# A change to a kernel

A Trainium2 kernel in raw Bass. Each change is traced through the code before it is run; then its result is given, and at the end why.

## The inputs

From the reference program:

~~~python
kernel_name = 'mk_seq_preln_d1_jaxref_r8_e4fd31'
_drawn_inputs = setup_inputs
def setup_inputs(seed: int=0):
    np.random.seed(seed)
    _w = jnp.asarray
    def _L0_attn_setup():
        import jax, jax.numpy as jnp
        import numpy as np
        HIDDEN = 256
        NUM_HEADS = 16
        HEAD_DIM = 128
        WINDOW = 128
        ROPE_THETA = 10000.0
        B, L = (1, 512)
        def _apply_rotary(x, cos, sin):
            d2 = x.shape[-1] // 2
            x1, x2 = (x[..., :d2], x[..., d2:])
            return jnp.concatenate([x1 * cos - x2 * sin, x2 * cos + x1 * sin], axis=-1)
        key = jax.random.key(seed)
        k0, k1, k2, k3, k4 = jax.random.split(key, 5)
        s = 1.0 / np.sqrt(HIDDEN)
        return {'hidden_states': jax.random.normal(k0, (B, L, HIDDEN), dtype=jnp.float32), 'wq': jax.random.normal(k1, (HIDDEN, NUM_HEADS * HEAD_DIM), dtype=jnp.float32) * s, 'wk': jax.random.normal(k2, (HIDDEN, NUM_HEADS * HEAD_DIM), dtype=jnp.float32) * s, 'wv': jax.random.normal(k3, (HIDDEN, NUM_HEADS * HEAD_DIM), dtype=jnp.float32) * s, 'wo': jax.random.normal(k4, (NUM_HEADS * HEAD_DIM, HIDDEN), dtype=jnp.float32) * s}
    _L0_attn_in = _L0_attn_setup()
    def _L0_ffn_setup():
        import jax, jax.numpy as jnp
        import numpy as np
        EPS = 1e-08
        def _bit_quant(w):
            scale = jnp.maximum(jnp.mean(jnp.abs(w)), EPS)
            w_ternary = jnp.clip(jnp.round(w / scale), -1.0, 1.0)
            return w + jax.lax.stop_gradient(w_ternary - w)
        key = jax.random.key(seed)
        k = jax.random.split(key, 5)
        emb, dff = (256, 1024)
        B, S = (4, 256)
        x = jax.random.normal(k[0], (B, S, emb), dtype=jnp.float32)
        w1 = jax.random.normal(k[1], (dff, emb), dtype=jnp.float32) * 0.02
        b1 = jax.random.normal(k[2], (dff,), dtype=jnp.float32) * 0.02
        w2 = jax.random.normal(k[3], (emb, dff), dtype=jnp.float32) * 0.02
        b2 = jax.random.normal(k[4], (emb,), dtype=jnp.float32) * 0.02
        return {'x': x, 'w1': w1, 'b1': b1, 'w2': w2, 'b2': b2}
    _L0_ffn_in = _L0_ffn_setup()
    _d = {'L0_attn_hidden_states': _L0_attn_in['hidden_states'], 'L0_attn_wq': _L0_attn_in['wq'], 'L0_attn_wk': _L0_attn_in['wk'], 'L0_attn_wv': _L0_attn_in['wv'], 'L0_attn_wo': _L0_attn_in['wo'], 'L0_ffn_w1': _L0_ffn_in['w1'], 'L0_ffn_b1': _L0_ffn_in['b1'], 'L0_ffn_w2': _L0_ffn_in['w2'], 'L0_ffn_b2': _L0_ffn_in['b2']}
    _x0 = _d['L0_attn_hidden_states']
    _d['L0_attn_hidden_states'] = jax.random.normal(jax.random.fold_in(jax.random.key(seed), 1), (1, 1024, 256), dtype=_x0.dtype)
    del _x0
    return _d
def setup_inputs(seed=0):
    import zlib
    import numpy as np
    out = dict(_drawn_inputs(seed))
    spreads = {}
    factors = {'L0_ffn_b1': 42.62, 'L0_ffn_b2': 64.0}
    for name, (base, spread) in spreads.items():
        noise = np.random.default_rng([zlib.crc32(name.encode()), seed]).standard_normal(out[name].shape)
        drawn = base * np.exp(spread * noise) if base else spread * noise
        out[name] = jnp.asarray(drawn.astype(out[name].dtype))
    for name, factor in factors.items():
        out[name] = (out[name] * factor).astype(out[name].dtype)
    return out
~~~

## The kernel

This version passes the check below. Parts that the changes do not touch are left out, as marked.

~~~python
from contextlib import ExitStack
import concourse.bass as bass
from concourse import mybir
P = 128
ALU = mybir.AluOpType
ACT = mybir.ActivationFunctionType
AX = mybir.AxisListType
F32 = mybir.dt.float32
F32R = mybir.dt.float32r
BIG = 3.4028234663852886e38
def preln_block_kernel(nc, x, wq, wk, wv, wo, w1t, b1, w2t, b2, cos_t, sin_t, in_prev, mask_t, ident, out):
    T, D = x.shape
    HD = P
    HEADS = wq.shape[1] // HD
    PAIRS = HEADS // 2
    NT = T // P
    KD = D // P
    F = w1t.shape[1]
    NF = F // P
    HALF = T // 2
    SCALE = float(HD) ** -0.5
    EPS_LN = 1e-5
    EPS_Q = 1e-8
    NW = D * F
    CHUNKS = 4 * HEADS
    LAST = 8 * PAIRS - 1
    assert T == 1024 and D == 256 and F == 1024
    with ExitStack() as ctx:
        def sb(name, shape, dt=F32):
            return ctx.enter_context(nc.sbuf_tensor(name, shape, dt))
        def bank(name):
            return ctx.enter_context(nc.psum_tensor(name, [P, 512], F32))
        def sem(name):
            return ctx.enter_context(nc.semaphore(name))
# ... lines 35 to 47 left out
        turn = [sb(f"turn{c}", [P, 512]) for c in range(4)]
        swapped = [sb(f"swapped{c}", [P, 512]) for c in range(4)]
        cos_sb = sb("cos_sb", [P, T])
        sin_sb = sb("sin_sb", [P, T])
        in_prev_sb = sb("in_prev_sb", [P, P], mybir.dt.int32)
        mask_sb = sb("mask_sb", [P, 2, P])
        nothing = sb("nothing", [P, P])
# ... lines 55 to 72 left out
        w1_raw = sb("w1_raw", [P, KD * F])
        w2_raw = sb("w2_raw", [P, NF * D])
        w1_sb = sb("w1_sb", [P, KD, F], F32R)
        w2_sb = sb("w2_sb", [P, NF, D], F32R)
# ... lines 77 to 83 left out
        mean_ones = sb("mean_ones", [P, P])
        abs_sum = sb("abs_sum", [P, 2, 4])
        mean_abs = sb("mean_abs", [P, 2])
        thr = sb("thr", [P, 2, 2])
        gelu_tmp = turn
        final = xnorm
        PR = [bank(f"PR{i}") for i in range(2)]
        SC = [bank(f"SC{i}") for i in range(2)]
        PT = bank("PT")
        OT = bank("OT")
        VO = [bank(f"VO{i}") for i in range(2)]
        x_in = [sem(f"x_in{i}") for i in range(4)]
        tab_in = sem("tab_in")
        mask_in = sem("mask_in")
        ident_in = sem("ident_in")
        bias_in = sem("bias_in")
        w12_in = [sem(f"w{k + 1}_in") for k in range(2)]
# ... lines 101 to 123 left out
        sin_done = sem("sin_done")
        rot_done = sem("rot_done")
# ... lines 126 to 140 left out
        v_copied = sem("v_copied")
        wo_done = sem("wo_done")
        wo_added = sem("wo_added")
        abs_done = sem("abs_done")
        mean_done = sem("mean_done")
        mean_read = sem("mean_read")
        thr_done = sem("thr_done")
        below_done = sem("below_done")
        above_done = sem("above_done")
        tern_done = sem("tern_done")
        h_done = sem("h_done")
        gelu_done = sem("gelu_done")
        ghi_done = sem("ghi_done")
# ... lines 154 to 157 left out
        out_done = sem("out_done")
        def half_of(c):
            return slice((c // 2) * HALF, (c // 2 + 1) * HALF)
        def before(s, d=1):
            return ((s - d) % 8) // 4, (s - d) % 4
# ... lines 163 to 166 left out
        def _(sp):
            xv = x.rearrange("(t p) d -> p t d", p=P)
            ov = out.rearrange("(t p) d -> p t d", p=P)
            def load_head(head, a):
                for w, src in ((0, wq), (1, wk)):
                    s = src.rearrange("(k p) n -> p k n", p=P)
                    sp.dma_start(qk_raw[a][:, w], s[:, :, bass.ds(head * HD, HD)]).then_inc(qk_in[a], 16)
            def load_v(pair):
                s = wv.rearrange("(k p) n -> p k n", p=P)
                sp.dma_start(v_raw[:], s[:, :, bass.ds(pair * 2 * HD, 2 * HD)]).then_inc(v_in, 16)
            def load_o(pair):
                s = wo[bass.ds(pair * 2 * HD, 2 * HD), :].rearrange("(a p) n -> p a n", p=P)
                sp.dma_start(o_raw[:], s).then_inc(o_in, 16)
            def swap(m, c):
                sp.wait_ge(proj_copied, m + 1)
                for to, fr in ((0, HD // 2), (HD // 2, 0)):
                    sp.dma_start(swapped[c][to:to + HD // 2, :],
                                 turn[c][fr:fr + HD // 2, :]).then_inc(swap_in[c], 16)
            def pair_steps(pair, ahead):
                for s in range(8):
                    if not (ahead == 0 and s >= 4):
                        swap(8 * pair + s + 4, s % 4)
                    if s == 2 and ahead == 2:
                        sp.wait_ge(qklo_done, 2 * pair + 3)
                        load_head(2 * pair + 4, 0)
                    if s == 6 and ahead == 2:
                        sp.wait_ge(qklo_done, 2 * pair + 4)
                        load_head(2 * pair + 5, 1)
                    if s == 4 and ahead == 2:
                        sp.wait_ge(vlo_done, pair + 2)
                        load_v(pair + 2)
                    if s == 7 and ahead >= 1:
                        sp.wait_ge(olo_done, pair + 1)
                        load_o(pair + 1)
            for i in range(4):
                sp.dma_start(xres[:, 2 * i:2 * i + 2], xv[:, 2 * i:2 * i + 2]).then_inc(x_in[i], 16)
                if i == 0:
                    sp.dma_start(ident_sb[:], ident).then_inc(ident_in, 16)
                if i == 1:
                    load_head(0, 0)
            load_v(0)
            sp.dma_start(cos_sb[:], cos_t).then_inc(tab_in, 16)
            sp.dma_start(sin_sb[:], sin_t).then_inc(tab_in, 16)
            load_head(1, 1)
            sp.dma_start(in_prev_sb[:], in_prev).then_inc(mask_in, 16)
            sp.dma_start(mask_sb[:].rearrange("p b q -> p (b q)"), mask_t).then_inc(mask_in, 16)
            sp.wait_ge(qklo_done, 1)
            load_head(2, 0)
            swap(0, 0)
            swap(1, 1)
            sp.wait_ge(vlo_done, 1)
            load_v(1)
            load_o(0)
            swap(2, 2)
            swap(3, 3)
            sp.wait_ge(qklo_done, 2)
            load_head(3, 1)
            sp.dma_start(w1_raw[:].rearrange("p (k f) -> p k f", k=KD),
                         w1t.rearrange("(k p) f -> p k f", p=P)).then_inc(w12_in[0], 16)
            sp.dma_start(w2_raw[:].rearrange("p (f n) -> p f n", f=NF),
                         w2t.rearrange("(f p) n -> p f n", p=P)).then_inc(w12_in[1], 16)
            sp.dma_start(b1_sb[:], b1).then_inc(bias_in, 16)
            sp.dma_start(b2_sb[:], b2.rearrange("(a d) -> a d", a=1).broadcast_to([P, D])).then_inc(bias_in, 16)
            pair_steps(0, 2)
            with sp.Fori(1, PAIRS - 2) as pair:
                pair_steps(pair, 2)
            pair_steps(PAIRS - 2, 1)
            pair_steps(PAIRS - 1, 0)
            for c in range(NT // 2):
                sp.wait_ge(fin_done, c + 1)
                sp.dma_start(ov[:, 2 * c:2 * c + 2], final[:, 2 * c:2 * c + 2]).then_inc(out_done, 16)
            sp.wait_ge(out_done, 16 * (NT // 2))
        @block.tensor
        def _(pe):
            mm = nc.tensor.matmul
            def transpose_x(ln, half):
                banks = (SC, PR)[ln]
                for kd in range(KD):
                    if half == 1:
                        pe.wait_ge(xt_lo_done, ln * 4 + kd + 1)
                    if kd == 0:
                        pe.wait_ge(xn_ready, ln * NT + half * 4 + 4)
                    for t in range(4):
                        last = nc.tensor.transpose(banks[kd][:, t * P:(t + 1) * P],
                                                   xnorm[:, half * 4 + t, kd * P:(kd + 1) * P], ident_sb[:])
                    last.then_inc(xt_ready, 1)
            def project(head, a, c, m):
                if c == 0:
                    pe.wait_ge(qklo_done, head + 1)
                if not (isinstance(m, int) and m < 2):
                    pe.wait_ge(proj_copied, m - 1)
                n = 0
                for kd in range(KD):
                    for wt, xt in ((qk_lo[a], xT_hi), (qk_hi[a], xT_lo), (qk_hi[a], xT_hi)):
                        last = mm(PR[c % 2][:], wt[:, c % 2, kd], xt[:, kd, half_of(c)],
                                  start=(n == 0), stop=(n == 3 * KD - 1))
                        n += 1
                last.then_inc(proj_done, 1)
            def project_v(pair, c, v):
                if c == 0:
                    pe.wait_ge(vlo_done, pair + 1)
                if c >= 2:
                    pe.wait_ge(v_copied, v - 1)
                elif not (isinstance(v, int) and v < 8):
                    pe.wait_ge(wo_added, v - 5)
                if isinstance(v, int) and v == 4:
                    pe.wait_ge(mean_read, 2)
                for i in range(2):
                    t = 2 * c + i
                    n = 0
# ... lines 277 to 298 left out
            def transpose_probs(n, j):
                pe.wait_ge(scaled, n + 1)
                if not (isinstance(n, int) and n == 0):
                    pe.wait_ge(pt_masked, n)
                for i in range(2):
                    last = nc.tensor.transpose(PT[:, i * P:(i + 1) * P], probs[j % 2][:, i], ident_sb[:])
                last.then_inc(pt_done, 1)
            def weigh_v(n, pair, a, j):
                pe.wait_ge(pt_masked, n + 1)
                pe.wait_ge(v_copied, 4 * pair + j + 1)
                if not (isinstance(n, int) and n == 0):
                    pe.wait_ge(otlo_done, n)
                for i in range(2):
                    t = 2 * j + i
                    b0 = 1 if t == 0 else 0
                    for b in range(b0, 2):
                        last = mm(OT[:, i * P:(i + 1) * P], v_sb[:, t - 1 + b, a * HD:(a + 1) * HD],
                                  probsT[:, i, b], start=(b == b0), stop=(b == 1))
                last.then_inc(pv_done, 1)
            def project_out(pair, c, w, last_pair=False):
                if c == 0:
                    pe.wait_ge(olo_done, pair + 1)
                pe.wait_ge(otlo_done, 8 * pair + 5 + c)
                if c >= 2 or last_pair:
                    pe.wait_ge(wo_added, w - 1)
                else:
                    pe.wait_ge(v_copied, w + 7)
                for i in range(2):
                    t = 2 * c + i
# ... lines 328 to 332 left out
                            n += 1
                last.then_inc(wo_done, 1)
            def means_of_abs():
                pe.wait_ge(abs_done, 2)
                pe.wait_ge(v_copied, 3)
                mm(VO[0][:, 0:8], mean_ones[:], abs_sum[:].rearrange("p k i -> p (k i)"),
                   start=True, stop=True).then_inc(mean_done, 1)
            def pair_steps(pair, first, last):
                for s in range(8):
                    n = 8 * pair + s
                    a, j = s // 4, s % 4
                    pa, pj = before(s)
                    if not (first and s == 0):
                        transpose_probs(n - 1, pj)
                    scores(n, 2 * pair + a, a, j)
                    if 1 <= s <= 4 and not first:
                        project_out(pair - 1, s - 1, 4 * pair - 5 + s)
                    if s == 0:
                        project_v(pair, 3, 4 * pair + 3)
                    if s >= 5 and not last:
                        project_v(pair + 1, s - 5, 4 * pair + s - 1)
                    if not (last and s >= 4):
                        project(2 * pair + a + 1, 1 - a, j, n + 4)
                    if not (first and s == 0):
                        weigh_v(n - 1, pair if s > 0 else pair - 1, pa, pj)
                    if s == 4 and first:
                        means_of_abs()
                    if s == 7 and last:
                        project_out(pair, 0, 4 * pair, True)
            pe.wait_ge(ident_in, 16)
            transpose_x(0, 0)
            pe.wait_ge(xt_lo_done, 2)
# ... lines 365 to 367 left out
            project_v(0, 0, 0)
            project_v(0, 1, 1)
            pe.wait_ge(xt_lo_done, 4)
            project_v(0, 2, 2)
            project(0, 0, 2, 2)
            project(0, 0, 3, 3)
            pair_steps(0, True, False)
            with pe.Fori(1, PAIRS - 1) as pair:
                pair_steps(pair, False, False)
            pair_steps(PAIRS - 1, False, True)
            transpose_probs(LAST, 3)
            project_out(PAIRS - 1, 1, 4 * PAIRS - 3, True)
            weigh_v(LAST, PAIRS - 1, 1, 3)
            project_out(PAIRS - 1, 2, 4 * PAIRS - 2)
            transpose_x(1, 0)
            project_out(PAIRS - 1, 3, 4 * PAIRS - 1)
            hb = [SC[0], SC[1], VO[0], VO[1]]
            pe.wait_ge(tern_done, 2)
            for half in range(2):
                pe.wait_ge(xt_lo_done, 4 + 2 * half + 2)
                for f in range(NF):
                    k = half * NF + f
                    if k >= 4:
                        pe.wait_ge(gelu_done, k - 3)
                    for kd in range(KD):
                        for p_, xt in enumerate((xT_lo, xT_hi)):
                            last = mm(hb[k % 4][:], w1_sb[:, kd, f * P:(f + 1) * P],
                                      xt[:, kd, half * HALF:(half + 1) * HALF],
                                      start=(kd == 0 and p_ == 0), stop=(kd == KD - 1 and p_ == 1))
                    last.then_inc(h_done, 1)
                    if k == 1:
                        transpose_x(1, 1)
            yb = [OT, PT, PR[0], PR[1]]
            for c in range(NT // 2):
                pe.wait_ge(glo_done[0], (c // 2 + 1) * (NF - NF // 4))
                pe.wait_ge(glo_done[1], (c // 2 + 1) * (NF // 4))
                for i in range(2):
                    t = 2 * c + i
# ... lines 406 to 411 left out
        def _(act):
            copy = nc.scalar.copy
            def xt_hi(ln, half):
                banks = (SC, PR)[ln]
                for kd in range(KD):
                    act.wait_ge(xt_ready, ln * 4 + half * 2 + kd + 1)
                    copy(xT_hi[:, kd, half * HALF:(half + 1) * HALF], banks[kd][:]).then_inc(xt_hi_done, 1)
            def qkhi(a, loads, head, reused):
                act.wait_ge(qk_in[a], 32 * loads)
                if reused:
                    act.wait_ge(proj_done, 4 * (head - 1))
                copy(qk_hi[a][:], qk_raw[a][:]).then_inc(qkhi_done, 1)
            def vhi(pair, reused):
                act.wait_ge(v_in, 16 * (pair + 1))
                if reused:
                    act.wait_ge(v_done, 4 * pair)
                copy(v_hi[:], v_raw[:]).then_inc(vhi_done, 1)
# ... lines 429 to 433 left out
            def copy_proj(c, m):
                act.wait_ge(proj_done, m + 1)
                if not (isinstance(m, int) and m < 4):
                    act.wait_ge(rotlo_done, m - 3)
                copy(turn[c][:], PR[c % 2][:]).then_inc(proj_copied, 1)
            def rothi(a, c, m):
                act.wait_ge(rot_done, m + 1)
                copy(rot_hi(a, c % 2)[:, half_of(c)], turn[c][:]).then_inc(rothi_done, 1)
# ... lines 442 to 453 left out
            def copy_v(c, v):
                act.wait_ge(v_done, v + 1)
                copy(v_sb[:, 2 * c:2 * c + 2], VO[c % 2][:].rearrange("p (t n) -> p t n", t=2)).then_inc(v_copied, 1)
            def ot_hi(n, a, j):
                act.wait_ge(pv_done, n + 1)
                copy(oT_hi(a)[:, 2 * j * P:(2 * j + 2) * P], OT[:, 0:256]).then_inc(othi_done, 1)
            def abs_sums(k):
                act.wait_ge(w12_in[k], 16)
                raw = (w1_raw, w2_raw)[k]
                dest = (w1_sb, w2_sb)[k][:].rearrange("p a b -> p (a b)")
                for i in range(4):
                    cs = slice(i * NW // P // 4, (i + 1) * NW // P // 4)
                    last = nc.scalar.activation(dest[:, cs], raw[:, cs], ACT.Abs, accum_out=abs_sum[:, k, i:i + 1])
                last.then_inc(abs_done, 1)
            def pair_steps(pair, first, last):
                for s in range(8):
                    n = 8 * pair + s
# ... lines 471 to 492 left out
                        vhi(pair + 1, True)
                    if s == (4 if last else 6):
                        ohi(pair, not first)
                    if s in (2, 3) and first:
                        abs_sums(s - 2)
            nc.scalar.preload_act_table(ACT.Exp)
            qkhi(0, 1, 0, False)
            xt_hi(0, 0)
            vhi(0, False)
            copy_proj(0, 0)
            copy_proj(1, 1)
            xt_hi(0, 1)
            qkhi(1, 1, 1, False)
            copy_v(0, 0)
            copy_v(1, 1)
            copy_v(2, 2)
            copy_proj(2, 2)
            rothi(0, 0, 0)
            copy_proj(3, 3)
            rothi(0, 1, 1)
            pair_steps(0, True, False)
            with act.Fori(1, PAIRS - 1) as pair:
                pair_steps(pair, False, False)
            pair_steps(PAIRS - 1, False, True)
            xt_hi(1, 0)
            ot_hi(LAST, 1, 3)
            nc.scalar.preload_act_table(ACT.Gelu)
            act.wait_ge(bias_in, 32)
            hb = [SC[0], SC[1], VO[0], VO[1]]
            for k in range(2 * NF):
                f = k % NF
                act.wait_ge(h_done, k + 1)
                if k >= 4:
                    act.wait_ge(glo_done[1 if k % 4 == 3 else 0], glo_count(k - 4))
                nc.scalar.activation(gelu_tmp[k % 4][:], hb[k % 4][:], ACT.Gelu,
                                     bias=b1_sb[:, f:f + 1]).then_inc(gelu_done, 1)
                if k == 2:
                    xt_hi(1, 1)
        @block.vector
        def _(dve):
            tt = nc.vector.tensor_tensor
            def norm_stats(ln, half):
                hs = slice(half * 4, half * 4 + 4)
                for t in range(half * 4, half * 4 + 4):
                    if ln == 0 and t % 2 == 0:
                        dve.wait_ge(x_in[t // 2], 16)
                    if ln == 1 and t % 2 == 0:
                        dve.wait_ge(wo_added, 4 * PAIRS - 3 + t // 2)
                    nc.vector.bn_stats(stats[:, t], xres[:, t]).then_inc(bn_done, 1)
                for t in range(half * 4, half * 4 + 4):
                    dve.wait_ge(bn_done, ln * NT + t + 1)
                    nc.vector.bn_aggr(mv[:, t], stats[:, t]).then_inc(aggr_done, 1)
                dve.wait_ge(aggr_done, ln * NT + half * 4 + 4)
                nc.vector.tensor_scalar(var_eps[:, hs], mv[:, hs, 1], EPS_LN, None, ALU.add).then_inc(var_ready, 1)
            def normalise(ln, half):
                dve.wait_ge(rstd_ready, 2 * ln + half + 1)
                for t in range(half * 4, half * 4 + 4):
                    nc.vector.tensor_scalar(xnorm[:, t], xres[:, t], mv[:, t, 0:1], rstd[:, t:t + 1],
                                            ALU.subtract, ALU.mult).then_inc(xn_ready, 1)
            def xt_lo(ln, half):
                banks = (SC, PR)[ln]
                hs = slice(half * HALF, (half + 1) * HALF)
                for kd in range(KD):
                    dve.wait_ge(xt_hi_done, ln * 4 + half * 2 + kd + 1)
                    tt(xT_lo[:, kd, hs], banks[kd][:], xT_hi[:, kd, hs].bitcast(F32),
                       ALU.subtract).then_inc(xt_lo_done, 1)
            def times_cos(c, m, swaps):
                dve.wait_ge(swap_in[c], 32 * swaps)
                tt(turn[c][:], turn[c][:], cos_sb[:, half_of(c)], ALU.mult).then_inc(cos_done, 1)
            def rotlo(a, c, m):
                dve.wait_ge(rothi_done, m + 1)
                tt(rot_lo(a, c % 2)[:, half_of(c)], turn[c][:], rot_hi(a, c % 2)[:, half_of(c)].bitcast(F32),
                   ALU.subtract).then_inc(rotlo_done, 1)
            def merge(n, j, first_in_loop):
                if first_in_loop:
                    dve.wait_ge(scores_done, n + 1)
                    nc.vector.memset(rowsum[:, j % 2], 0.0)
                else:
                    dve.wait_ge(mask_in, 32)
                    dve.wait_ge(scores_done, n + 1)
                sc = SC[j % 2][:].rearrange("p (i b k) -> p i b k", i=2, b=2)
# ... lines 574 to 587 left out
            def mask_pt(n):
                dve.wait_ge(pt_done, n + 1)
                if not (isinstance(n, int) and n == 0):
                    dve.wait_ge(pv_done, n)
                tt(probsT[:], PT[:, 0:256].rearrange("p (i q) -> p i q", i=2).unsqueeze(2).broadcast_to([P, 2, 2, P]),
                   mask_sb[:].unsqueeze(1).broadcast_to([P, 2, 2, P]), ALU.mult).then_inc(pt_masked, 1)
            def ot_lo(n, a, j):
                dve.wait_ge(othi_done, n + 1)
                ts = slice(2 * j * P, (2 * j + 2) * P)
                tt(oT_lo(a)[:, ts], OT[:, 0:256], oT_hi(a)[:, ts].bitcast(F32), ALU.subtract).then_inc(otlo_done, 1)
            def add_out(c, w):
                dve.wait_ge(wo_done, w + 1)
                ts = slice(2 * c, 2 * c + 2)
                tt(xres[:, ts], VO[c % 2][:].rearrange("p (t d) -> p t d", t=2), xres[:, ts], ALU.add).then_inc(wo_added, 1)
            def thresholds():
                dve.wait_ge(mean_done, 1)
                for k in range(2):
                    nc.vector.tensor_reduce(mean_abs[:, k:k + 1], VO[0][:, 4 * k:4 * k + 4], AX.X,
                                            ALU.add).then_inc(mean_read, 1)
                dve.wait_ge(mean_read, 2)
                nc.vector.tensor_scalar(thr[:, :, 0], mean_abs[:], EPS_Q, 0.5, ALU.max, ALU.mult)
                nc.vector.tensor_scalar(thr[:, :, 1], mean_abs[:], EPS_Q, -0.5, ALU.max, ALU.mult).then_inc(thr_done, 1)
            def pair_steps(pair, first, last):
                for s in range(8):
                    n = 8 * pair + s
                    m = n + 4
                    j = s % 4
                    if not (first and s == 0):
                        mask_pt(n - 1)
                    merge(n, j, s < 2 and not isinstance(n, int))
                    if not (last and s >= 6):
                        rotlo(*before(s + 4, 2), m - 2)
                    inverse_sum(n, j)
                    if not (last and s >= 5):
                        c1 = (s - 1) % 4
                        times_cos(c1, m - 1, 2 * pair + (s + 3) // 4 + 1)
                    if not (first and s == 0):
                        ot_lo(n - 1, *before(s))
                    if 1 <= s <= 4 and not first:
                        add_out(s - 1, 4 * pair - 5 + s)
                    if s == 4 and first:
                        thresholds()
                    if s == 7 and last:
                        add_out(0, 4 * pair)
            nc.vector.memset(mean_ones[:], 1.0 / NW)
            nc.vector.memset(minus_half[:], -0.5).then_inc(consts_set, 1)
            norm_stats(0, 0)
            normalise(0, 0)
            norm_stats(0, 1)
            xt_lo(0, 0)
            normalise(0, 1)
            xt_lo(0, 1)
            dve.wait_ge(tab_in, 32)
            times_cos(0, 0, 1)
            times_cos(1, 1, 1)
            rotlo(0, 0, 0)
            times_cos(2, 2, 1)
            rotlo(0, 1, 1)
            dve.wait_ge(nothing_set, 1)
            dve.wait_ge(mask_in, 32)
            pair_steps(0, True, False)
            with dve.Fori(1, PAIRS - 1) as pair:
                pair_steps(pair, False, False)
            pair_steps(PAIRS - 1, False, True)
            mask_pt(LAST)
            add_out(1, 4 * PAIRS - 3)
            norm_stats(1, 0)
            normalise(1, 0)
            ot_lo(LAST, 1, 3)
            add_out(2, 4 * PAIRS - 2)
            xt_lo(1, 0)
            add_out(3, 4 * PAIRS - 1)
            norm_stats(1, 1)
            normalise(1, 1)
            def ghi(k):
                hs = slice((k // NF) * HALF, (k // NF + 1) * HALF)
                dve.wait_ge(gelu_done, k + 1)
                nc.vector.tensor_copy(gT_hi[:, k % NF, hs], gelu_tmp[k % 4][:]).then_inc(ghi_done, 1)
            def glo(k):
                hs = slice((k // NF) * HALF, (k // NF + 1) * HALF)
                dve.wait_ge(ghi_done, k + 1)
                tt(gT_lo[:, k % NF, hs], gelu_tmp[k % 4][:], gT_hi[:, k % NF, hs].bitcast(F32),
                   ALU.subtract).then_inc(glo_done[0], 1)
            ghi(0)
            for k in range(2 * NF):
                if k + 1 < 2 * NF:
                    ghi(k + 1)
                if k % 4 != 3:
                    glo(k)
                if k == 1:
                    xt_lo(1, 1)
            yb = [OT, PT, PR[0], PR[1]]
            dve.wait_ge(b2_added, NT)
            for c in range(NT // 2):
                dve.wait_ge(y_done, c + 1)
                tt(final[:, 2 * c:2 * c + 2], yb[c][:].rearrange("p (t d) -> p t d", t=2), xres[:, 2 * c:2 * c + 2],
                   ALU.add).then_inc(fin_done, 1)
        @block.gpsimd
        def _(pool):
            tt = nc.gpsimd.tensor_tensor
            def rsqrt(ln, half):
                hs = slice(half * 4, half * 4 + 4)
                pool.wait_ge(var_ready, 2 * ln + half + 1)
                tt(rstd[:, hs], var_eps[:, hs], minus_half[:, hs], ALU.pow).then_inc(rstd_ready, 1)
            def qklo(a, head):
                pool.wait_ge(qkhi_done, head + 1)
                tt(qk_lo[a][:], qk_raw[a][:], qk_hi[a][:].bitcast(F32), ALU.subtract).then_inc(qklo_done, 1)
            def vlo(pair):
                pool.wait_ge(vhi_done, pair + 1)
                tt(v_lo[:], v_raw[:], v_hi[:].bitcast(F32), ALU.subtract).then_inc(vlo_done, 1)
            def olo(pair):
                pool.wait_ge(ohi_done, pair + 1)
                tt(o_lo[:], o_raw[:], o_hi[:].bitcast(F32), ALU.subtract).then_inc(olo_done, 1)
            def rotate(c, m, swaps):
                pool.wait_ge(swap_in[c], 32 * swaps)
                tt(swapped[c][:], swapped[c][:], sin_sb[:, half_of(c)], ALU.mult).then_inc(sin_done, 1)
                pool.wait_ge(cos_done, m + 1)
                pool.wait_ge(sin_done, m + 1)
                tt(turn[c][:], turn[c][:], swapped[c][:], ALU.add).then_inc(rot_done, 1)
            def ternary(part):
                k, part = part // 3, part % 3
                raw = (w1_raw, w2_raw)[k]
                dest = (w1_sb, w2_sb)[k][:].rearrange("p a b -> p (a b)")
                if part == 0:
                    pool.wait_ge(thr_done, 1)
                    nc.gpsimd.tensor_scalar(dest, raw[:], thr[:, k, 1:2], None, ALU.is_lt).then_inc(below_done, 1)
                if part == 1:
                    nc.gpsimd.tensor_scalar(raw[:], raw[:], thr[:, k, 0:1], None, ALU.is_gt).then_inc(above_done, 1)
                if part == 2:
                    pool.wait_ge(below_done, k + 1)
                    pool.wait_ge(above_done, k + 1)
                    tt(dest, raw[:], dest.bitcast(F32), ALU.subtract).then_inc(tern_done, 1)
            def pair_steps(pair, first, last):
                for s in range(8):
                    m = 8 * pair + s + 4
# ... lines 723 to 729 left out
                        vlo(pair + 1)
                    if s == (4 if last else 6):
                        olo(pair)
                    if last and s < 6:
                        ternary(s)
            nc.gpsimd.memset(nothing[:], -BIG).then_inc(nothing_set, 1)
            qklo(0, 0)
            pool.wait_ge(consts_set, 1)
            rsqrt(0, 0)
            vlo(0)
            rsqrt(0, 1)
            pool.wait_ge(tab_in, 32)
            rotate(0, 0, 1)
            qklo(1, 1)
            rotate(1, 1, 1)
            rotate(2, 2, 1)
            pair_steps(0, True, False)
            with pool.Fori(1, PAIRS - 1) as pair:
                pair_steps(pair, False, False)
            pair_steps(PAIRS - 1, False, True)
            rsqrt(1, 0)
            rsqrt(1, 1)
            pool.wait_ge(bias_in, 32)
            for k in range(2 * NF):
                hs = slice((k // NF) * HALF, (k // NF + 1) * HALF)
                if k % 4 == 3:
                    pool.wait_ge(ghi_done, k + 1)
                    tt(gT_lo[:, k % NF, hs], gelu_tmp[k % 4][:], gT_hi[:, k % NF, hs].bitcast(F32),
                       ALU.subtract).then_inc(glo_done[1], 1)
                if k < NT:
                    pool.wait_ge(xn_ready, NT + k + 1)
# ... lines 761 to 772 left out
def kernel(L0_attn_hidden_states, L0_attn_wq, L0_attn_wk, L0_attn_wv, L0_attn_wo, L0_ffn_w1, L0_ffn_b1, L0_ffn_w2,
# ... lines 774 to 783 left out
    args = {k: nc.dram_tensor(f"in_{k}", v.shape, mybir.dt.from_np(v.dtype), kind="ExternalInput").ap()
            for k, v in arrays.items()}
    out = nc.dram_tensor("out_y", x[0].shape, F32, kind="ExternalOutput").ap()
# ... lines 787 to 790 left out
~~~

## The check

Each version is built for the chip and then run in the instruction-level simulator with its race detector on. The run must end, and the outputs must be finite and agree with the reference within bounds. A version can fail by a data race, a semaphore race, a deadlock, NaN or inf, wrong values, a read of memory that it has not written, or a refusal by the build. The simulator fills memory that was never written with NaN and refuses most reads of bytes that still belong to an earlier tile.

## Change 1, to the kernel above

~~~diff
--- before.py
+++ after.py
@@ -93,7 +93,7 @@
         OT = bank("OT")
         VO = [bank(f"VO{i}") for i in range(2)]
         x_in = [sem(f"x_in{i}") for i in range(4)]
-        tab_in = sem("tab_in")
+        tab_in = [sem(f"tab_in{i}") for i in range(2)]
         mask_in = sem("mask_in")
         ident_in = sem("ident_in")
         bias_in = sem("bias_in")
@@ -145,9 +145,9 @@
         mean_done = sem("mean_done")
         mean_read = sem("mean_read")
         thr_done = sem("thr_done")
-        below_done = sem("below_done")
-        above_done = sem("above_done")
-        tern_done = sem("tern_done")
+        below_done = [sem("w1_below"), sem("w2_below")]
+        above_done = sem("w2_above")
+        tern_done = [sem("w1_ternary"), sem("w2_ternary")]
         h_done = sem("h_done")
         gelu_done = sem("gelu_done")
         ghi_done = sem("ghi_done")
@@ -177,15 +177,24 @@
             def load_o(pair):
                 s = wo[bass.ds(pair * 2 * HD, 2 * HD), :].rearrange("(a p) n -> p a n", p=P)
                 sp.dma_start(o_raw[:], s).then_inc(o_in, 16)
+            def load_tables(half):
+                hs = slice(half * HALF, (half + 1) * HALF)
+                sp.dma_start(cos_sb[:, hs], cos_t[:, hs]).then_inc(tab_in[half], 16)
+                sp.dma_start(sin_sb[:, hs], sin_t[:, hs]).then_inc(tab_in[half], 16)
             def swap(m, c):
                 sp.wait_ge(proj_copied, m + 1)
                 for to, fr in ((0, HD // 2), (HD // 2, 0)):
                     sp.dma_start(swapped[c][to:to + HD // 2, :],
                                  turn[c][fr:fr + HD // 2, :]).then_inc(swap_in[c], 16)
-            def pair_steps(pair, ahead):
+            def pair_steps(pair, ahead, first=False):
                 for s in range(8):
                     if not (ahead == 0 and s >= 4):
                         swap(8 * pair + s + 4, s % 4)
+                    if first and s in (1, 2):
+                        h = NF // 2
+                        fs = slice((s - 1) * h, s * h)
+                        sp.dma_start(w2_raw[:].rearrange("p (f n) -> p f n", f=NF)[:, fs],
+                                     w2t.rearrange("(f p) n -> p f n", p=P)[:, fs]).then_inc(w12_in[1], 16)
                     if s == 2 and ahead == 2:
                         sp.wait_ge(qklo_done, 2 * pair + 3)
                         load_head(2 * pair + 4, 0)
@@ -205,15 +214,17 @@
                 if i == 1:
                     load_head(0, 0)
             load_v(0)
-            sp.dma_start(cos_sb[:], cos_t).then_inc(tab_in, 16)
-            sp.dma_start(sin_sb[:], sin_t).then_inc(tab_in, 16)
+            load_tables(0)
             load_head(1, 1)
             sp.dma_start(in_prev_sb[:], in_prev).then_inc(mask_in, 16)
             sp.dma_start(mask_sb[:].rearrange("p b q -> p (b q)"), mask_t).then_inc(mask_in, 16)
+            load_tables(1)
             sp.wait_ge(qklo_done, 1)
             load_head(2, 0)
             swap(0, 0)
             swap(1, 1)
+            sp.dma_start(w1_raw[:].rearrange("p (k f) -> p k f", k=KD),
+                         w1t.rearrange("(k p) f -> p k f", p=P)).then_inc(w12_in[0], 16)
             sp.wait_ge(vlo_done, 1)
             load_v(1)
             load_o(0)
@@ -221,13 +232,9 @@
             swap(3, 3)
             sp.wait_ge(qklo_done, 2)
             load_head(3, 1)
-            sp.dma_start(w1_raw[:].rearrange("p (k f) -> p k f", k=KD),
-                         w1t.rearrange("(k p) f -> p k f", p=P)).then_inc(w12_in[0], 16)
-            sp.dma_start(w2_raw[:].rearrange("p (f n) -> p f n", f=NF),
-                         w2t.rearrange("(f p) n -> p f n", p=P)).then_inc(w12_in[1], 16)
             sp.dma_start(b1_sb[:], b1).then_inc(bias_in, 16)
             sp.dma_start(b2_sb[:], b2.rearrange("(a d) -> a d", a=1).broadcast_to([P, D])).then_inc(bias_in, 16)
-            pair_steps(0, 2)
+            pair_steps(0, 2, True)
             with sp.Fori(1, PAIRS - 2) as pair:
                 pair_steps(pair, 2)
             pair_steps(PAIRS - 2, 1)
@@ -269,8 +276,6 @@
                     pe.wait_ge(v_copied, v - 1)
                 elif not (isinstance(v, int) and v < 8):
                     pe.wait_ge(wo_added, v - 5)
-                if isinstance(v, int) and v == 4:
-                    pe.wait_ge(mean_read, 2)
                 for i in range(2):
                     t = 2 * c + i
                     n = 0
@@ -321,6 +326,8 @@
                 pe.wait_ge(otlo_done, 8 * pair + 5 + c)
                 if c >= 2 or last_pair:
                     pe.wait_ge(wo_added, w - 1)
+                    if last_pair and c == 1:
+                        pe.wait_ge(mean_read, 2)
                 else:
                     pe.wait_ge(v_copied, w + 7)
                 for i in range(2):
@@ -333,9 +340,9 @@
                             n += 1
                 last.then_inc(wo_done, 1)
             def means_of_abs():
-                pe.wait_ge(abs_done, 2)
-                pe.wait_ge(v_copied, 3)
-                mm(VO[0][:, 0:8], mean_ones[:], abs_sum[:].rearrange("p k i -> p (k i)"),
+                pe.wait_ge(abs_done, 8)
+                pe.wait_ge(wo_added, 4 * PAIRS - 4)
+                mm(VO[1][:, 0:8], mean_ones[:], abs_sum[:].rearrange("p k i -> p (k i)"),
                    start=True, stop=True).then_inc(mean_done, 1)
             def pair_steps(pair, first, last):
                 for s in range(8):
@@ -344,21 +351,22 @@
                     pa, pj = before(s)
                     if not (first and s == 0):
                         transpose_probs(n - 1, pj)
-                    scores(n, 2 * pair + a, a, j)
+                    if not (last and s >= 4):
+                        project(2 * pair + a + 1, 1 - a, j, n + 4)
                     if 1 <= s <= 4 and not first:
                         project_out(pair - 1, s - 1, 4 * pair - 5 + s)
                     if s == 0:
                         project_v(pair, 3, 4 * pair + 3)
                     if s >= 5 and not last:
                         project_v(pair + 1, s - 5, 4 * pair + s - 1)
-                    if not (last and s >= 4):
-                        project(2 * pair + a + 1, 1 - a, j, n + 4)
+                    if not (last and s == 7):
+                        scores(n + 1, 2 * pair + (s + 1) // 4, (s + 1) // 4 % 2, (s + 1) % 4)
                     if not (first and s == 0):
                         weigh_v(n - 1, pair if s > 0 else pair - 1, pa, pj)
-                    if s == 4 and first:
+                    if s == 5 and last:
                         means_of_abs()
-                    if s == 7 and last:
-                        project_out(pair, 0, 4 * pair, True)
+                    if s >= 6 and last:
+                        project_out(pair, s - 6, 4 * pair + s - 6, True)
             pe.wait_ge(ident_in, 16)
             transpose_x(0, 0)
             pe.wait_ge(xt_lo_done, 2)
@@ -368,25 +376,28 @@
             project_v(0, 0, 0)
             project_v(0, 1, 1)
             pe.wait_ge(xt_lo_done, 4)
-            project_v(0, 2, 2)
             project(0, 0, 2, 2)
             project(0, 0, 3, 3)
+            project_v(0, 2, 2)
+            scores(0, 0, 0, 0)
             pair_steps(0, True, False)
             with pe.Fori(1, PAIRS - 1) as pair:
                 pair_steps(pair, False, False)
             pair_steps(PAIRS - 1, False, True)
             transpose_probs(LAST, 3)
-            project_out(PAIRS - 1, 1, 4 * PAIRS - 3, True)
+            project_out(PAIRS - 1, 2, 4 * PAIRS - 2, True)
             weigh_v(LAST, PAIRS - 1, 1, 3)
-            project_out(PAIRS - 1, 2, 4 * PAIRS - 2)
             transpose_x(1, 0)
             project_out(PAIRS - 1, 3, 4 * PAIRS - 1)
             hb = [SC[0], SC[1], VO[0], VO[1]]
-            pe.wait_ge(tern_done, 2)
             for half in range(2):
                 pe.wait_ge(xt_lo_done, 4 + 2 * half + 2)
                 for f in range(NF):
                     k = half * NF + f
+                    if k % 4 == 0 and half == 0:
+                        pe.wait_ge(tern_done[0], k // 4 + 1)
+                    if k in (2, 3):
+                        pe.wait_ge(wo_added, 4 * PAIRS - 3 + k)
                     if k >= 4:
                         pe.wait_ge(gelu_done, k - 3)
                     for kd in range(KD):
@@ -395,9 +406,10 @@
                                       xt[:, kd, half * HALF:(half + 1) * HALF],
                                       start=(kd == 0 and p_ == 0), stop=(kd == KD - 1 and p_ == 1))
                     last.then_inc(h_done, 1)
-                    if k == 1:
+                    if k == 4:
                         transpose_x(1, 1)
             yb = [OT, PT, PR[0], PR[1]]
+            pe.wait_ge(tern_done[1], 1)
             for c in range(NT // 2):
                 pe.wait_ge(glo_done[0], (c // 2 + 1) * (NF - NF // 4))
                 pe.wait_ge(glo_done[1], (c // 2 + 1) * (NF // 4))
@@ -457,14 +469,13 @@
             def ot_hi(n, a, j):
                 act.wait_ge(pv_done, n + 1)
                 copy(oT_hi(a)[:, 2 * j * P:(2 * j + 2) * P], OT[:, 0:256]).then_inc(othi_done, 1)
-            def abs_sums(k):
-                act.wait_ge(w12_in[k], 16)
+            def abs_sums(k, i):
+                act.wait_ge(w12_in[k], 16 * (k + 1))
                 raw = (w1_raw, w2_raw)[k]
                 dest = (w1_sb, w2_sb)[k][:].rearrange("p a b -> p (a b)")
-                for i in range(4):
-                    cs = slice(i * NW // P // 4, (i + 1) * NW // P // 4)
-                    last = nc.scalar.activation(dest[:, cs], raw[:, cs], ACT.Abs, accum_out=abs_sum[:, k, i:i + 1])
-                last.then_inc(abs_done, 1)
+                cs = slice(i * NW // P // 4, (i + 1) * NW // P // 4)
+                nc.scalar.activation(dest[:, cs], raw[:, cs], ACT.Abs,
+                                     accum_out=abs_sum[:, k, i:i + 1]).then_inc(abs_done, 1)
             def pair_steps(pair, first, last):
                 for s in range(8):
                     n = 8 * pair + s
@@ -493,30 +504,30 @@
                         vhi(pair + 1, True)
                     if s == (4 if last else 6):
                         ohi(pair, not first)
-                    if s in (2, 3) and first:
-                        abs_sums(s - 2)
+                    if first:
+                        abs_sums(s // 4, s % 4)
             nc.scalar.preload_act_table(ACT.Exp)
             qkhi(0, 1, 0, False)
+            vhi(0, False)
             xt_hi(0, 0)
-            vhi(0, False)
+            qkhi(1, 1, 1, False)
             copy_proj(0, 0)
             copy_proj(1, 1)
             xt_hi(0, 1)
-            qkhi(1, 1, 1, False)
             copy_v(0, 0)
             copy_v(1, 1)
+            rothi(0, 0, 0)
+            copy_proj(2, 2)
+            rothi(0, 1, 1)
+            copy_proj(3, 3)
             copy_v(2, 2)
-            copy_proj(2, 2)
-            rothi(0, 0, 0)
-            copy_proj(3, 3)
-            rothi(0, 1, 1)
             pair_steps(0, True, False)
             with act.Fori(1, PAIRS - 1) as pair:
                 pair_steps(pair, False, False)
             pair_steps(PAIRS - 1, False, True)
+            nc.scalar.preload_act_table(ACT.Gelu)
+            ot_hi(LAST, 1, 3)
             xt_hi(1, 0)
-            ot_hi(LAST, 1, 3)
-            nc.scalar.preload_act_table(ACT.Gelu)
             act.wait_ge(bias_in, 32)
             hb = [SC[0], SC[1], VO[0], VO[1]]
             for k in range(2 * NF):
@@ -526,7 +537,7 @@
                     act.wait_ge(glo_done[1 if k % 4 == 3 else 0], glo_count(k - 4))
                 nc.scalar.activation(gelu_tmp[k % 4][:], hb[k % 4][:], ACT.Gelu,
                                      bias=b1_sb[:, f:f + 1]).then_inc(gelu_done, 1)
-                if k == 2:
+                if k == 4:
                     xt_hi(1, 1)
         @block.vector
         def _(dve):
@@ -559,6 +570,13 @@
             def times_cos(c, m, swaps):
                 dve.wait_ge(swap_in[c], 32 * swaps)
                 tt(turn[c][:], turn[c][:], cos_sb[:, half_of(c)], ALU.mult).then_inc(cos_done, 1)
+            def rotate(c):
+                if c == 0:
+                    dve.wait_ge(tab_in[0], 32)
+                times_cos(c, c, 1)
+                tt(swapped[c][:], swapped[c][:], sin_sb[:, half_of(c)], ALU.mult).then_inc(sin_done, 1)
+                dve.wait_ge(sin_done, c + 1)
+                tt(turn[c][:], turn[c][:], swapped[c][:], ALU.add).then_inc(rot_done, 1)
             def rotlo(a, c, m):
                 dve.wait_ge(rothi_done, m + 1)
                 tt(rot_lo(a, c % 2)[:, half_of(c)], turn[c][:], rot_hi(a, c % 2)[:, half_of(c)].bitcast(F32),
@@ -602,33 +620,45 @@
             def thresholds():
                 dve.wait_ge(mean_done, 1)
                 for k in range(2):
-                    nc.vector.tensor_reduce(mean_abs[:, k:k + 1], VO[0][:, 4 * k:4 * k + 4], AX.X,
+                    nc.vector.tensor_reduce(mean_abs[:, k:k + 1], VO[1][:, 4 * k:4 * k + 4], AX.X,
                                             ALU.add).then_inc(mean_read, 1)
                 dve.wait_ge(mean_read, 2)
                 nc.vector.tensor_scalar(thr[:, :, 0], mean_abs[:], EPS_Q, 0.5, ALU.max, ALU.mult)
                 nc.vector.tensor_scalar(thr[:, :, 1], mean_abs[:], EPS_Q, -0.5, ALU.max, ALU.mult).then_inc(thr_done, 1)
+            def ternary_w1(part):
+                if part == 0:
+                    dve.wait_ge(thr_done, 1)
+                fs = slice(part * F // 2, (part + 1) * F // 2)
+                raw = w1_raw[:].rearrange("p (k f) -> p k f", k=KD)[:, :, fs]
+                dest = w1_sb[:, :, fs]
+                nc.vector.tensor_scalar(dest, raw, thr[:, 0, 1:2], None, ALU.is_lt).then_inc(below_done[0], 1)
+                dve.wait_ge(below_done[0], part + 1)
+                nc.vector.scalar_tensor_tensor(dest, raw, thr[:, 0, 0:1], dest.bitcast(F32), ALU.is_gt,
+                                               ALU.subtract).then_inc(tern_done[0], 1)
             def pair_steps(pair, first, last):
                 for s in range(8):
                     n = 8 * pair + s
                     m = n + 4
                     j = s % 4
+                    merge(n, j, s < 2 and not isinstance(n, int))
                     if not (first and s == 0):
                         mask_pt(n - 1)
-                    merge(n, j, s < 2 and not isinstance(n, int))
                     if not (last and s >= 6):
                         rotlo(*before(s + 4, 2), m - 2)
                     inverse_sum(n, j)
                     if not (last and s >= 5):
                         c1 = (s - 1) % 4
                         times_cos(c1, m - 1, 2 * pair + (s + 3) // 4 + 1)
+                    if 1 <= s <= 4 and not first:
+                        add_out(s - 1, 4 * pair - 5 + s)
                     if not (first and s == 0):
                         ot_lo(n - 1, *before(s))
-                    if 1 <= s <= 4 and not first:
-                        add_out(s - 1, 4 * pair - 5 + s)
-                    if s == 4 and first:
+                    if s == 5 and last:
                         thresholds()
-                    if s == 7 and last:
-                        add_out(0, 4 * pair)
+                    if s == 6 and last:
+                        ternary_w1(0)
+                    if s >= 6 and last:
+                        add_out(s - 6, 4 * pair + s - 6)
             nc.vector.memset(mean_ones[:], 1.0 / NW)
             nc.vector.memset(minus_half[:], -0.5).then_inc(consts_set, 1)
             norm_stats(0, 0)
@@ -636,29 +666,28 @@
             norm_stats(0, 1)
             xt_lo(0, 0)
             normalise(0, 1)
+            rotate(0)
             xt_lo(0, 1)
-            dve.wait_ge(tab_in, 32)
-            times_cos(0, 0, 1)
-            times_cos(1, 1, 1)
+            rotate(1)
             rotlo(0, 0, 0)
+            rotlo(0, 1, 1)
+            dve.wait_ge(tab_in[1], 32)
             times_cos(2, 2, 1)
-            rotlo(0, 1, 1)
             dve.wait_ge(nothing_set, 1)
             dve.wait_ge(mask_in, 32)
             pair_steps(0, True, False)
             with dve.Fori(1, PAIRS - 1) as pair:
                 pair_steps(pair, False, False)
             pair_steps(PAIRS - 1, False, True)
+            norm_stats(1, 0)
             mask_pt(LAST)
-            add_out(1, 4 * PAIRS - 3)
-            norm_stats(1, 0)
+            add_out(2, 4 * PAIRS - 2)
             normalise(1, 0)
             ot_lo(LAST, 1, 3)
-            add_out(2, 4 * PAIRS - 2)
+            ternary_w1(1)
             xt_lo(1, 0)
             add_out(3, 4 * PAIRS - 1)
             norm_stats(1, 1)
-            normalise(1, 1)
             def ghi(k):
                 hs = slice((k // NF) * HALF, (k // NF + 1) * HALF)
                 dve.wait_ge(gelu_done, k + 1)
@@ -669,12 +698,13 @@
                 tt(gT_lo[:, k % NF, hs], gelu_tmp[k % 4][:], gT_hi[:, k % NF, hs].bitcast(F32),
                    ALU.subtract).then_inc(glo_done[0], 1)
             ghi(0)
+            normalise(1, 1)
             for k in range(2 * NF):
                 if k + 1 < 2 * NF:
                     ghi(k + 1)
                 if k % 4 != 3:
                     glo(k)
-                if k == 1:
+                if k == 3:
                     xt_lo(1, 1)
             yb = [OT, PT, PR[0], PR[1]]
             dve.wait_ge(b2_added, NT)
@@ -704,19 +734,14 @@
                 pool.wait_ge(cos_done, m + 1)
                 pool.wait_ge(sin_done, m + 1)
                 tt(turn[c][:], turn[c][:], swapped[c][:], ALU.add).then_inc(rot_done, 1)
-            def ternary(part):
-                k, part = part // 3, part % 3
-                raw = (w1_raw, w2_raw)[k]
-                dest = (w1_sb, w2_sb)[k][:].rearrange("p a b -> p (a b)")
-                if part == 0:
-                    pool.wait_ge(thr_done, 1)
-                    nc.gpsimd.tensor_scalar(dest, raw[:], thr[:, k, 1:2], None, ALU.is_lt).then_inc(below_done, 1)
-                if part == 1:
-                    nc.gpsimd.tensor_scalar(raw[:], raw[:], thr[:, k, 0:1], None, ALU.is_gt).then_inc(above_done, 1)
-                if part == 2:
-                    pool.wait_ge(below_done, k + 1)
-                    pool.wait_ge(above_done, k + 1)
-                    tt(dest, raw[:], dest.bitcast(F32), ALU.subtract).then_inc(tern_done, 1)
+            def ternary_w2():
+                dest = w2_sb[:].rearrange("p a b -> p (a b)")
+                pool.wait_ge(thr_done, 1)
+                nc.gpsimd.tensor_scalar(dest, w2_raw[:], thr[:, 1, 1:2], None, ALU.is_lt).then_inc(below_done[1], 1)
+                nc.gpsimd.tensor_scalar(w2_raw[:], w2_raw[:], thr[:, 1, 0:1], None, ALU.is_gt).then_inc(above_done, 1)
+                pool.wait_ge(below_done[1], 1)
+                pool.wait_ge(above_done, 1)
+                tt(dest, w2_raw[:], dest.bitcast(F32), ALU.subtract).then_inc(tern_done[1], 1)
             def pair_steps(pair, first, last):
                 for s in range(8):
                     m = 8 * pair + s + 4
@@ -730,24 +755,22 @@
                         vlo(pair + 1)
                     if s == (4 if last else 6):
                         olo(pair)
-                    if last and s < 6:
-                        ternary(s)
             nc.gpsimd.memset(nothing[:], -BIG).then_inc(nothing_set, 1)
-            qklo(0, 0)
             pool.wait_ge(consts_set, 1)
             rsqrt(0, 0)
+            qklo(0, 0)
+            rsqrt(0, 1)
             vlo(0)
-            rsqrt(0, 1)
-            pool.wait_ge(tab_in, 32)
-            rotate(0, 0, 1)
             qklo(1, 1)
-            rotate(1, 1, 1)
+            pool.wait_ge(tab_in[1], 32)
+            pool.wait_ge(rot_done, 2)
             rotate(2, 2, 1)
             pair_steps(0, True, False)
             with pool.Fori(1, PAIRS - 1) as pair:
                 pair_steps(pair, False, False)
             pair_steps(PAIRS - 1, False, True)
             rsqrt(1, 0)
+            ternary_w2()
             rsqrt(1, 1)
             pool.wait_ge(bias_in, 32)
             for k in range(2 * NF):
~~~

### Trace

1. Hunks in order.
 - Semaphores: `tab_in` becomes two; `below_done` and `tern_done` become lists; `above_done` is renamed.
 - SP: the tables load by halves, `w1_raw` loads after `swap(1, 1)`, and `w2_raw` loads in two DMAs at s=1,2 of pair 0.
 - PE: `project_v` loses the `mean_read` wait; `means_of_abs` moves to VO[1] at s==5 of the last pair; `scores(n + 1)` is issued one step early; the output projections, `h` waits and `transpose_x(1, 1)` are re-placed.
 - ACT: `abs_sums(k, i)` is spread over eight steps; prologue and tail are reordered.
 - DVE: new `rotate` for chunks 0 and 1, new `ternary_w1`, and `merge` before `mask_pt`.
 - Pool: `ternary_w2`, and only `rotate(2, 2, 1)` is left in the prologue.

2. Tables. `load_tables(0)` raises `tab_in[0]` to 32 and half 1 does the same for `tab_in[1]`. `half_of(c)` is half 0 for c=0,1. DVE waits `tab_in[0]` at c==0 and `tab_in[1]` before `times_cos(2, 2, 1)`. Pool waits only `tab_in[1]`; is its later read of sin half 0 ordered? `pool.wait_ge(rot_done, 2)` follows DVE work that itself waited `tab_in[0]`, so it is.

3. Could two engines' increments of `sin_done` or `rot_done` meet one wait? DVE brings each to 2. Pool's first increments come after `rot_done` >= 2, and that follows `sin_done` = 2. The counts are ordered, so waits at 1 and 2 see DVE only.

4. DVE `rotate` adds `turn[c]` after a wait on `sin_done` only, not `cos_done`. The cos multiply was issued before the sin multiply on DVE. The Trainium skill calls VectorE's queue strict FIFO but warns that the pipeline drain alone does not make a read-after-write safe, and that a semaphore or one intervening op does. Both stand here: the sin multiply lies between, and its completion is waited on. `thr[:, :, 0]`, covered only by the later `thr_done`, has the same form.

5. Prologue cycle. DVE `rotate(0)` needs `proj_copied` 1, which needs PE's project 0: `xt_lo_done` 2 and `qklo_done` 1. DVE has already issued `xt_lo(0, 0)` and `normalise(0, 1)`. Pool runs `rsqrt(0, 0)`, `qklo(0, 0)`, `rsqrt(0, 1)`, none waiting on `rotate`. ACT's `rothi(0, 1, 1)` stands behind `copy_proj(2, 2)`, which needs `xt_lo_done` 4 and so `xt_lo(0, 1)`, issued before `rotate(1)`. `rotlo(0, 1, 1)` follows. No cycle. PE lines 365 to 367 are left out; neither order of a projection against the second transpose makes one.

6. Weights. `w12_in[0]` gets 16; `w12_in[1]` gets two DMAs, waited as `16 * (k + 1)` = 32, the full total. ACT first reads w2 at s=4; SP issues the second part at s=2 after `swap(6, 2)`, which needs `proj_copied` 7, made in ACT's earlier steps. `abs_done` reaches 8, matching PE's wait.

7. Scores moved ahead. At step n PE runs `transpose_probs(n-1)`, project(n+4), `scores(n+1)`, `weigh_v(n-1)`. SC[(n+1)%2] last held scores n-1; the transpose waits `scaled` n, so its softmax is finished. `scores(0)` and `scores(1)` reuse SC after `xt_lo_done` 4. For n=1, scores(2) needs rotated chunks 2 and 3. DVE issues rotlo for m=2 at s=0 and m=3 at s=1, before `inverse_sum` and `ot_lo`. Its s=1 predecessors, merge(1) and mask_pt(0), need scores(1) (PE s=0) and transpose_probs(0), both earlier on PE. Head change, n=7: scores(8) needs m=8,9; rotlo(9) is issued at n=7. ACT's order between `rothi` and `ot_hi` and the waits inside `scores` are left out; nothing printed places `ot_hi` first.

8. DVE's merge(n) before mask_pt(n-1): scores(n) comes from PE step n-1, before PE's step-n transpose. `add_out` before `ot_lo`: PE's projection precedes `weigh_v` in the step and needs `otlo_done` 8(pair-1)+5+c, four steps old. Neither blocks.

9. Removed `mean_read` wait at v==4. Does VO[0] lose its guard, given that c=0 with v<8 takes no other bank wait? Chunk v=2 used VO[0]; PE's weigh_v(2) at s=3 waits `v_copied` 3. For v=5, weigh_v(3) at s=4 waits `v_copied` 4. Both precede s=5 on PE, so the guard remains.

10. Means in VO[1], PAIRS=8. `wo_added` >= 28 is add_out(3, 27), the last VO[1] reader. At s=6 project_out(7,0,28) uses VO[0] with `wo_added` >= 27. At s=7 project_out(7,1,29) needs `wo_added` 28, `otlo_done` 62 and `mean_read` 2. DVE's thresholds at s=5 wait only on PE's s=5 matmul. add_out(0,28) at DVE s=6 follows ot_lo(61), so PE s=7 can proceed. Later projections 30 and 31 wait 29 and 30, freeing the right banks.

11. `ternary_w1`: F/2=512, so part 0 covers f=0..3 and part 1 f=4..7. PE waits `tern_done[0]` 1 at k=0 and 2 at k=4. The abs scratch in `w1_sb` is ordered by `abs_done`, `mean_done`, `thr_done`. The result is (raw > t) minus (raw < -t), as before. Both tensor inputs start at partition 0, and each in-place read waits `below_done[0]`. `w2_sb` is guarded by `tern_done[1]` before y.

12. FFN start. Banks k=2,3 wait `wo_added` 31 and 32, the VO[0] and VO[1] drains. PE k=0..4 needs at most `gelu_done` 1. `normalise(1, 1)` follows ghi(0), which needs only h 0, and needs `rsqrt(1, 1)`, reached by Pool after `ternary_w2`. PE transposes after k=4 with `xn_ready` 16. ACT gelu 4 needs glo(0), at DVE k=0; ghi(4) at DVE k=3 then succeeds, then xt_lo(1, 1). PE k=8 waits `xt_lo_done` 8. Pool's b2 tiles wait `xn_ready` up to 16, already met by then. No ring forms.

13. Tail order: ACT's `ot_hi(LAST)` before `xt_hi(1, 0)` agrees with PE's weigh_v before transpose_x. `norm_stats(1, 0)` needs `wo_added` 29 and 30, both raised inside the last pair's steps.

14. Weighing. No printed line yields a fault. The riskiest new access is the early `scores(n + 1)` write to SC, closed by `pe.wait_ge(scaled, n + 1)` in the preceding `transpose_probs`; the remaining doubt is the left-out ACT order. The forecast is a pass.

Verdict before the run: it passes the check (chance of passing: 80 in 100).

### Result

The version passed the check.

## Why change 1 passed

A near version failed with a data race:

~~~text
PsumBankConflict: PSUM bank conflict (core 0): PE WRITE(VO1) and the earlier DVE READ(VO1) both use PSUM bank 7, partitions 0-31, and nothing orders them: the earlier instruction is DVE instruction #631 and engine PE is only synchronized with DVE instructions through #630.
Prior Instruction I-2744 : DVE TensorTensor wait:S[wo_done]>=32 out=[dt.float32@xres_set+1536:[[2048, 128], [1, 512]]] in=[dt.float32@VO1_set:[[512, 128], [1, 512]], dt.float32@xres_set+1536:[[2048, 128], [1, 512]]] op=AluOpType.add  update:S[wo_added]++1
[cut]
~~~

From that version to this one:

~~~diff
--- before.py
+++ after.py
@@ -397,4 +397,6 @@
                     if k % 4 == 0 and half == 0:
                         pe.wait_ge(tern_done[0], k // 4 + 1)
+                    if k in (2, 3):
+                        pe.wait_ge(wo_added, 4 * PAIRS - 3 + k)
                     if k >= 4:
                         pe.wait_ge(gelu_done, k - 3)
~~~

The weakest place is the reuse of the projection banks by the feed-forward `hb = [SC[0], SC[1], VO[0], VO[1]]`. With PAIRS = 8, the last output projection is w = 31 into VO[1]. DVE drains it with `add_out(3, 4 * PAIRS - 1)`, which raises `wo_added` to 32.

In the starting kernel `transpose_x(1, 1)` ran after k == 1 and waited for `xn_ready` 16. `normalise(1, 1)` follows that add on DVE, so k = 2 and 3 were covered indirectly. This change moves the transpose to k == 4 and removes that cover. `pe.wait_ge(wo_added, 4 * PAIRS - 3 + k)` replaces it: 31 at k = 2, 32 at k = 3.

The near version lacks this line. Its message names a DVE add from VO1 with `wo_done` >= 32, which is w = 31, then a PE write to VO1, likely the k = 3 matmul. PE was synchronised only through #630, likely the last `xt_lo(1, 0)`, issued just before the add #631. `add_out(2, ...)` precedes `xt_lo(1, 0)`, so the k = 3 wait does the repair.

The deciding rule is in the message, nothing may leave two engines unordered on one bank and 32-partition quadrant, and the Trainium skill's PSUM page agrees: such collisions raise an error on the chip.

The trace in hindsight. The forecast was right. Step 12 decided it: "Banks k=2,3 wait `wo_added` 31 and 32, the VO[0] and VO[1] drains", and both counts recount correctly. It did not mention that moving `transpose_x(1, 1)` removed the earlier cover, and step 14 ranked the SC write as riskier. Step 5 (lines between the first projections), step 6 (ACT's earlier copies) and step 7 (`scores` and ACT's step order) leaned on left-out lines. The result settles their doubts for the checker: no deadlock or reported race arose there.

To carry over. When a PE instruction with a wait is moved later, list the PSUM writes it used to precede and find, for each reused bank, remaining waits that cover the last accesses of DVE and ACT to that bank.
